# A change to a kernel

A Trainium2 kernel in raw Bass. Each change is traced through the code before it is run; then its result is given, and at the end why.

## The inputs

The reference program's inputs, by name, type and shape:

~~~text
L0_attn_x: float32 [8, 256, 128]
L0_attn_W_in: float32 [256, 128]
L0_attn_W_conv: float32 [128, 1, 4]
L0_attn_b_conv: float32 [128]
L0_attn_W_xproj: float32 [32, 128]
L0_attn_W_dt: float32 [128, 128]
L0_attn_b_dt: float32 [128]
L0_attn_A_log: float32 [128, 16]
L0_attn_ln_gamma: float32 [128]
L0_attn_ln_beta: float32 [128]
L0_attn_W_out: float32 [128, 128]
L0_attn_b_out: float32 [128]
L0_ffn_gate_w: float32 [8, 128]
L0_ffn_gate_up_w: float32 [8, 1024, 128]
L0_ffn_down_w: float32 [8, 128, 512]
~~~

## The kernel

This version passes the check below. Parts that the changes do not touch are left out, as marked.

~~~python
from contextlib import ExitStack
import concourse.bass as bass
from concourse import mybir
ALU = mybir.AluOpType
ACT = mybir.ActivationFunctionType
AX = mybir.AxisListType
F32 = mybir.dt.float32
F32R = mybir.dt.float32r
BF16 = mybir.dt.bfloat16
I32 = mybir.dt.int32
U32 = mybir.dt.uint32
P = 128
B, L, D = 8, 256, 128
T = B * L
C = T // P
GROUPS, GC = 4, C // 4
GT = GC * P
E, F, TOPK = 8, 512, 2
FC = F // P
# ... lines 20 to 27 stand in the diff
BLEN = L + PAD
EPS = 1e-5
BC_PARTS = 3
BCR = BC_PARTS * 2 * N
# ... lines 32 to 38 left out
V_BCONV, V_BDT, V_GAMMA, V_BETA, V_CONV = 0, 1, 2, 3, 4
V_ALOG = V_CONV + TAPS
V_COLS = V_ALOG + N
# ... lines 42 to 48 stand in the diff
            return ctx.enter_context(nc.sbuf_tensor(name, shape, dt))
        def sem(name):
            return ctx.enter_context(nc.semaphore(name))
        xn_dram = [nc.dram_tensor(f"xn_rows_{l}", (T, D), F32).ap() for l in range(2)]
        y_dram = [nc.dram_tensor(f"expert_rows_{l}", (TOPK * T, D), F32).ap() for l in range(2)]
        ps = ctx.enter_context(nc.psum_tensor("ps", [P, 8, 512], F32))
        consts = sb("consts", [P, K_COLS])
        vectors = sb("vectors", [P, V_COLS])
        mats = sb("mats", [P, M_COLS])
        ident = consts[:, K_IDENT:K_IDENT + P]
        tri_b = sb("tri_b", [P, P], BF16)
        ones_b = sb("ones_b", [P, P], BF16)
# ... lines 61 to 68 stand in the diff
        out_w = sb("out_w", [P, P])
        out_c = sb("out_c", [P, P])
        beta_b = sb("beta_b", [P, P])
        neg_a = sb("neg_a", [P, N])
        x = sb("x", [P, C, D])
        xn = sb("xn", [P, C, D])
        xnT = sb("xnT", [P, B, BLEN])
# ... lines 76 to 85 stand in the diff
        beats = shared[:, 0:C * E * E].rearrange("p (c e o) -> p c e o", c=C, e=E)
        rank = sb("rank", [P, C, E])
# ... lines 88 to 109 left out
        in_row = shared[:, at_row:at_tile].bitcast(BF16).rearrange("p (a j r) -> p a j r", a=2, j=JP)
        in_tile = shared[:, at_tile:at_ids].bitcast(BF16).rearrange("p (j t) -> p j t", j=J)
        ids_rhs = shared[:, at_ids:at_ids + J * NT].bitcast(BF16).rearrange("p (j v t) -> p j v t", j=J, v=2)
# ... lines 113 to 119 left out
        exp_i = sb("exp_i", [P, NT], I32)
        xg = sb("xg", [P, RING, D])
        xT_hi = sb("xT_hi", [P, RING, P], F32R)
# ... lines 123 to 130 stand in the diff
        gate = sb("gate", [P, T])
# ... lines 132 to 143 stand in the diff
        w_hi_done, w_lo_done = sem("w_hi_done"), sem("w_lo_done")
        dve_order, act_order, pool_order = sem("dve_order"), sem("act_order"), sem("pool_order")
# ... lines 146 to 152 stand in the diff
        picked_ready, prefix_ready = sem("picked_ready"), sem("prefix_ready")
        onehot_ready, onehot_used = sem("onehot_ready"), sem("onehot_used")
        ids_ready, index_ready = sem("ids_ready"), sem("index_ready")
        gathered = [sem(f"gathered_{r}") for r in range(RING)]
        scattered = [sem(f"scattered_{r}") for r in range(RING)]
        x_turned, xT_hi_done, xT_ready = sem("x_turned"), sem("xT_hi_done"), sem("xT_ready")
# ... lines 159 to 176 stand in the diff
        def batch_pair(q):
            return xnT[:, 2 * q:2 * q + 2, PAD:BLEN]
        def grp(g):
            return slice(g * GC, (g + 1) * GC)
        block = ctx.enter_context(nc.Block())
        @block.sync
        def _(sp):
            for g in range(GROUPS):
                sp.dma_start(x[:, grp(g), :], x_in[:, grp(g), :]).then_inc(x_loaded[g], 16)
# ... lines 186 to 188 left out
            sp.dma_start(vectors[:], vectors_in).then_inc(vectors_in_s, 16)
            for e in range(E):
                if e >= 2:
                    sp.wait_ge(w_hi_done, e - 1)
                    sp.wait_ge(w_lo_done, e - 1)
                sp.dma_start(staging[:, e % 2, :], experts_in[:, e, :]).then_inc(w_loaded[e % 2], 16)
            for l in range(2):
                rows = xn_dram[l].rearrange("(c p) d -> p c d", p=P)
                y_rows = y_dram[l].rearrange("(k c p) d -> p k c d", k=TOPK, p=P)
                for g in range(GROUPS):
                    sp.wait_ge(xn_ready, 2 * l * GROUPS + g + 1)
                    sp.dma_start(rows[:, grp(g), :], xn[:, grp(g), :]).then_inc(xn_stored[g], 16)
                for r in range(RING):
                    sp.wait_ge(scattered[r], 16 * (l + 1) * (NT // RING))
                for g in range(GROUPS):
                    if l or g == 3:
                        sp.wait_ge(x_moved, l * GROUPS + g - 2)
                    for k in range(TOPK):
                        sp.dma_start(ybuf[:, g % 3, k], y_rows[:, k, grp(g), :]).then_inc(y_loaded[g % 3], 16)
            for g in range(GROUPS):
                sp.wait_ge(x_moved, GROUPS + g + 1)
                sp.dma_start(out[:, grp(g), :], x[:, grp(g), :]).then_inc(stored, 16)
            sp.wait_ge(stored, 16 * GROUPS)
        @block.gpsimd
        def _(pool):
            order = [0]
            def chain(ins):
                order[0] += 1
                ins.then_inc(pool_order, 1)
                pool.wait_ge(pool_order, order[0])
            pool.memset(ones_b[:], 1.0)
# ... lines 220 to 229 stand in the diff
                    r = t % RING
                    if t >= RING:
                        pool.wait_ge(x_turned, t0 + t - RING + 1)
                    pool.indirect_dma_start(
                        out=xg[:, r, :], out_offset=None, in_=xn_dram[l],
                        in_offset=bass.IndirectOffsetOnAxis(ap=get_i[:, t:t + 1].bitcast(U32), axis=0),
                        bounds_check=T - 1, oob_is_err=False).then_inc(gathered[r], 16)
                def put(t):
                    pool.wait_ge(y_ready, t0 + t + 1)
                    pool.indirect_dma_start(
                        out=y_dram[l], in_=ysb[:, t % RING, :], in_offset=None,
                        out_offset=bass.IndirectOffsetOnAxis(ap=put_i[:, t:t + 1].bitcast(U32), axis=0),
                        bounds_check=TOPK * T - 1, oob_is_err=False).then_inc(scattered[t % RING], 16)
# ... lines 243 to 245 left out
                for t in range(RING):
                    get(t)
                for t in range(NT):
                    if t + RING < NT:
# ... lines 250 to 255 stand in the diff
                pool.wait_ge(cb_added, 1)
                for q in range(GROUPS):
                    cols = slice(q * GT, (q + 1) * GT)
                    pool.wait_ge(bc_rest_done, q + 1)
                    chain(pool.tensor_copy(bc[32:64, cols], bc_rest[32:64, :]))
                    pool.tensor_copy(bc[64:96, cols], bc_rest[64:96, :]).then_inc(bc_mid_done, 1)
                    pool.wait_ge(bc_mid_done, q + 1)
                    pool.tensor_tensor(bc[64:96, cols], bc_rest[64:96, :], bc[64:96, cols],
                                       ALU.subtract).then_inc(bc_ready, 1)
                    pool.wait_ge(bc_ready, q + 1)
                def step(k, n, ring_new):
                    pool.wait_ge(h_ready, k + 1)
# ... lines 268 to 297 stand in the diff
            order = [0]
# ... lines 299 to 347 stand in the diff
                    if q >= 2:
                        act.wait_ge(gate_ready, q - 1)
# ... lines 350 to 372 stand in the diff
                for n in range(N):
                    step(0, n, n < 2)
# ... lines 375 to 390 stand in the diff
            nc.scalar.copy(conv_w[:].rearrange("p a b -> p (a b)"), ps[:, 5, :]).then_inc(setup_copied, 1)
            act.wait_ge(setup_mm, 2)
            nc.scalar.copy(out_w[:], ps[:, 6, 0:P]).then_inc(setup_copied, 1)
            nc.scalar.activation(neg_a[:], vectors[:, V_ALOG:V_ALOG + N], ACT.Exp).then_inc(act_order, 1)
            order[0] += 1
            act.wait_ge(act_order, order[0])
            nc.scalar.mul(neg_a[:], neg_a[:], -1.0).then_inc(act_order, 1)
# ... lines 398 to 406 stand in the diff
            LNB = (0, 4, 4)
            def turn_group(s):
                for g in range(GROUPS):
                    pe.wait_ge(xn_ready, s * GROUPS + g + 1)
                    if g >= 2:
                        pe.wait_ge(xnT_ready, s * GROUPS + g - 1)
# ... lines 413 to 422 stand in the diff
                    for c in range(GC):
                        at = 2 * g + c // 2, PAD + (c % 2) * P
                        m = pe.matmul(ps[:, 2, (g * GC + c) * E:(g * GC + c + 1) * E],
# ... lines 426 to 441 left out
                    m.then_inc(onehot_used, 1)
            def ffn(l):
# ... lines 444 to 497 stand in the diff
                        pe.wait_ge(gate_ready, q - 1)
                    pe.wait_ge(xnT_ready, GROUPS + q + 1)
# ... lines 500 to 502 left out
                    pe.matmul(ps[:, 2 + q % 2, :], mats[:, M_INZ:M_INZ + D], batch_pair(q),
                              start=True, stop=True).then_inc(xz_done, 1)
                for q in range(GROUPS):
# ... lines 506 to 512 stand in the diff
                              start=True, stop=True).then_inc(proj_done, 1)
                def spread_bc(q, n, first):
                    k = q * N + n
                    if not first:
                        pe.wait_ge(bx_ready, k - 1)
                    pe.matmul(ps[:, n % 2, :], sel_b[0:BCR, n:n + 1].to_broadcast([BCR, P]),
                              bc[0:BCR, bass.ds(q * GT, GT)], start=True, stop=True).then_inc(b_spread, 1)
                    if not first:
                        pe.wait_ge(c_copied, k - 1)
                    pe.matmul(ps[:, 2 + n % 2, :], sel_b[0:BCR, N + n:N + n + 1].to_broadcast([BCR, P]),
                              bc[0:BCR, bass.ds(q * GT, GT)], start=True, stop=True).then_inc(c_spread, 1)
                def sum_states(q, n, first):
                    k = q * N + n
                    pe.wait_ge(hc_ready, k + 1)
                    if n == 0 and not first:
                        pe.wait_ge(yT_ready, q)
                    pe.matmul(ps[:, 6, :], ident, hc[:, n % 4, :], start=(n == 0), stop=(n == N - 1)
# ... lines 530 to 536 left out
                with pe.Fori(1, GROUPS - 1) as q:
# ... lines 538 to 544 left out
                for q in range(GROUPS):
# ... lines 546 to 548 left out
                    for c in range(GC):
                        m = pe.transpose(ps[:, q % 2, c * P:(c + 1) * P], xnT[:, 2 * q + c // 2, PAD + (c % 2) * P:PAD + (c % 2) * P + P], ident)
                    m.then_inc(y_turned, 1)
                    for c in range(GC):
# ... lines 553 to 558 stand in the diff
            pe.wait_ge(consts_ready, 1)
            for k in range(TAPS):
# ... lines 561 to 563 left out
            pe.matmul(ps[:, 7, 0:P], beta_b[:], mats[:, M_OUT:M_OUT + D], start=True, stop=True).then_inc(setup_mm, 1)
# ... lines 565 to 572 left out
        def _(dve):
            order = [0]
            def chain(ins):
# ... lines 576 to 587 stand in the diff
                chain(i)
                for c in range(GC):
                    i = dve.bn_aggr(mv[:, g * GC + c, :], stats[:, g * GC + c, :])
                chain(i)
                dve.tensor_scalar(var_e[:, grp(g)], mv[:, grp(g), 1], EPS, None, ALU.add).then_inc(ready_sem, 1)
            def normalise(s, arrive):
                for g in range(GROUPS + 1):
                    if g < GROUPS:
                        arrive(g)
# ... lines 597 to 603 stand in the diff
                            i = dve.tensor_scalar(xn[:, c, :], x[:, c, :], mv[:, c, 0:1], rstd[:, c:c + 1],
                                                  ALU.subtract, ALU.mult)
                        i.then_inc(xn_ready, 1)
            def route(l):
                dve.wait_ge(logits_ready, l + 1)
                chain(dve.tensor_copy(lg[:].rearrange("p c e -> p (c e)"), ps[:, 2, 0:C * E]))
                dve.memset(shared[:, 0:C * E * E].rearrange("p (c o) -> p c o", c=C)[:, :, 0:E * E:E + 1], 0.0)
# ... lines 611 to 617 left out
                chain(i)
                chain(dve.tensor_reduce(rank[:], beats[:], AX.X, ALU.add))
                dve.tensor_scalar(picked[:, 0:C, :], rank[:], 2.0, None, ALU.is_lt).then_inc(picked_ready, 1)
                dve.tensor_scalar(top[:, 0], rank[:], 0.0, None, ALU.is_equal)
                chain(dve.tensor_scalar(top[:, 1], rank[:], 1.0, None, ALU.is_equal))
                chain(dve.tensor_tensor(prod[:], top[:], spread(lg[:], 1, [P, TOPK, C, E]), ALU.mult))
                chain(dve.tensor_reduce(lsel[:], prod[:], AX.X, ALU.add))
                dve.tensor_tensor(ldiff[:], lsel[:, 1], lsel[:, 0], ALU.subtract).then_inc(ldiff_ready, 1)
                dve.wait_ge(prefix_ready, l + 1)
                counts = ps[:, 3, C * E:(C + 1) * E]
                chain(dve.tensor_tensor(over[:], spread(counts, 2, [P, E, C]),
                                        spread(consts[:, K_TILE:K_TILE + C], 1, [P, E, C]), ALU.is_gt))
                chain(dve.tensor_reduce(ntile[:], over[:], AX.X, ALU.add))
# ... lines 631 to 645 left out
                dve.tensor_tensor(ids_rhs[:, :, 0, :], in_tile[:],
                                  spread(consts[:, K_JP1:K_JP1 + J], 2, [P, J, NT]), ALU.mult)
                dve.tensor_scalar(ids_rhs[:, :, 1, :], in_tile[:], consts[:, K_P:K_P + 1], None, ALU.mult)
# ... lines 649 to 654 left out
                chain(dve.tensor_tensor(le_end[:], spread(iota[:, 0:NT], 2, [P, NT, E]),
                                        spread(tile_end[:], 1, [P, NT, E]), ALU.is_ge))
                chain(dve.tensor_reduce(exp_f[:], le_end[:], AX.X, ALU.add))
                dve.tensor_scalar(exp_i[:], exp_f[:], float(E - 1), None, ALU.min)
                dve.wait_ge(e2_ready, l + 1)
                chain(dve.tensor_scalar(den[:], e2[:], 1.0, None, ALU.add))
                chain(dve.reciprocal(den[:], den[:]))
                dve.tensor_scalar(half_w[:, 0], den[:], 0.5, None, ALU.mult)
                chain(dve.tensor_tensor(half_w[:, 1], den[:], e2[:], ALU.mult))
                chain(dve.tensor_scalar(half_w[:, 1], half_w[:, 1], 0.5, None, ALU.mult))
                dve.wait_ge(onehot_used, (l + 1) * GROUPS)
                chain(dve.tensor_copy(ids[:].rearrange("p v t -> p (v t)"), ps[:, 4, 0:2 * NT]))
                chain(dve.scalar_tensor_tensor(out=id128[:], in0=ids[:, 0], scalar=float(P), in1=ids[:, 1],
                                               op0=ALU.mult, op1=ALU.add))
                chain(dve.tensor_scalar(empty[:], id128[:], 1.0, float(TOPK * T + P), ALU.is_lt, ALU.mult))
                chain(dve.scalar_tensor_tensor(out=put_i[:], in0=empty[:], scalar=-float(P), in1=id128[:],
                                               op0=ALU.add, op1=ALU.add))
# ... lines 672 to 711 stand in the diff
                for k in range(TOPK):
                    for c in range(GC):
                        at = g * GC + c
                        i = dve.scalar_tensor_tensor(out=x[:, at, :], in0=ybuf[:, g % 3, k, c, :],
                                                     scalar=half_w[:, k, at:at + 1], in1=x[:, at, :],
                                                     op0=ALU.mult, op1=ALU.add)
                    if k == 0:
                        chain(i)
                i.then_inc(x_moved, 1)
                dve.wait_ge(x_moved, l * GROUPS + g + 1)
            def mamba():
                for q in range(GROUPS):
                    dve.wait_ge(silu_done, q + 1)
                    dve.tensor_tensor(gate[:, q * GT:(q + 1) * GT], ps[:, 2 + q % 2, :], silu[:, q % 2, :],
                                      ALU.mult).then_inc(gate_ready, 1)
                for q in range(GROUPS):
                    cols = slice(q * GT, (q + 1) * GT)
                    dve.wait_ge(bc_hi_done, q + 1)
                    if q:
                        dve.wait_ge(bc_ready, q)
                    dve.tensor_tensor(bc_rest[32:64, :], ps[32:64, 6 + q % 2, :], bc[32:64, cols], ALU.subtract)
# ... lines 733 to 742 stand in the diff
                    at = xnT[:, bass.ds(q * 2, 2), PAD:BLEN]
                    dve.tensor_tensor(at, ps[:, 6, :].rearrange("p (b t) -> p b t", b=2), at,
                                      ALU.add).then_inc(yT_ready, 1)
                def step(q, n, first):
                    k = q * N + n
                    dve.wait_ge(b_spread, k + 1)
                    dve.tensor_tensor(bx[:, n % 2, :], ps[:, n % 2, :], gate[:, bass.ds(q * GT, GT)],
# ... lines 750 to 760 stand in the diff
                for n in range(N):
                    step(0, n, n < 2)
                with dve.Fori(1, GROUPS) as q:
                    for n in range(N):
                        step(q, n, False)
                        if n == 2:
                            y_add(q - 1)
                y_add(GROUPS - 1)
                dve.wait_ge(cb_added, 1)
# ... lines 770 to 776 stand in the diff
                        i = dve.scalar_tensor_tensor(out=x[:, at, :], in0=ps[:, 2 + q % 2, c * P:(c + 1) * P],
                                                     scalar=rstd[:, at:at + 1], in1=x[:, at, :],
                                                     op0=ALU.mult, op1=ALU.add)
# ... lines 780 to 783 left out
            normalise(0, lambda g: dve.wait_ge(x_loaded[g], 16))
# ... lines 785 to 787 left out
            for k in range(TAPS):
                dve.tensor_scalar(conv_rows[:, k, :], mats[:, M_INX:M_INX + D], vectors[:, V_CONV + k:V_CONV + k + 1],
                                  None, ALU.mult)
            dve.tensor_scalar(out_g[:], mats[:, M_OUT:M_OUT + D], vectors[:, V_GAMMA:V_GAMMA + 1], None, ALU.mult)
            dve.tensor_copy(beta_b[:], vectors[:, V_BETA:V_BETA + 1].to_broadcast([P, P])).then_inc(consts_ready, 1)
            route(0)
            dve.wait_ge(setup_mm, 3)
            dve.tensor_tensor(out_c[:], ps[:, 7, 0:P], mats[:, M_BOUT:M_BOUT + D], ALU.add).then_inc(setup_copied, 1)
            ffn(0)
            normalise(1, lambda g: add_experts(0, g))
            mamba()
            normalise(2, lambda g: dve.wait_ge(out_added, g + 1))
# ... lines 800 to 843 left out
~~~

## The check

Each version is built for the chip and then run in the instruction-level simulator with its race detector on. The run must end, and the outputs must be finite and agree with the reference within bounds. A version can fail by a data race, a semaphore race, a deadlock, NaN or inf, wrong values, a read of memory that it has not written, or a refusal by the build. The simulator fills memory that was never written with NaN and refuses most reads of bytes that still belong to an earlier tile.

## Change 1, to the kernel above

~~~diff
--- before.py
+++ after.py
@@ -20,8 +20,10 @@
 J = TOPK * C
 NT = (T * TOPK - E) // P + E
 RING = 3
-LOOPS = (NT - RING) // RING
-WCOLS = 2 * F + FC * D
+HEAD = 5
+LOOPS = (NT - 1 - HEAD) // RING
+GU = 2 * F
+WCOLS = GU + FC * D
 N = 16
 TAPS = 4
 PAD = TAPS
@@ -42,7 +44,16 @@
 M_INX, M_INZ, M_DT, M_OUT, M_BOUT, M_BC = 0, D, 2 * D, 3 * D, 4 * D, 5 * D
 M_GATE = M_BC + BCR
 M_COLS = M_GATE + E
-assert (NT - RING) % RING == 0
+assert HEAD + LOOPS * RING == NT - 1
+def past(value):
+    return not isinstance(value, int) or value > 0
+def tile_steps(engine, step):
+    for i in range(1, HEAD):
+        step(i, i % RING)
+    with engine.Fori(0, LOOPS) as m:
+        for u in range(RING):
+            step(m * RING + (HEAD + u), (HEAD + u) % RING)
+    step(NT - 1, (NT - 1) % RING)
 def macaron_block(nc, x_in, experts_in, consts_in, vectors_in, mats_in, out):
     with ExitStack() as ctx:
         def sb(name, shape, dt=F32):
@@ -61,8 +72,10 @@
         sel_b = sb("sel_b", [P, 2 * N], BF16)
         ones_f = sb("ones_f", [P, E])
         staging = sb("staging", [P, 2, WCOLS])
-        w_hi = sb("w_hi", [P, E, WCOLS], F32R)
-        w_lo = sb("w_lo", [P, E, WCOLS], F32R)
+        w_hi = sb("w_hi", [P, E, GU], F32R)
+        w_lo = sb("w_lo", [P, E, GU], F32R)
+        w_down = sb("w_down", [P, E, FC, 2, D], F32R)
+        neg_half = sb("neg_half", [P, C])
         conv_rows = sb("conv_rows", [P, TAPS, P])
         conv_w = sb("conv_w", [P, TAPS, P])
         out_g = sb("out_g", [P, P])
@@ -76,10 +89,6 @@
         stats = sb("stats", [P, C, 6])
         mv = sb("mv", [P, C, 2])
         var_e = sb("var_e", [P, C])
-        ln_v = sb("ln_v", [P, C])
-        rstd0 = sb("rstd0", [P, C])
-        nt0 = sb("nt0", [P, C])
-        nt1 = sb("nt1", [P, C])
         rstd = sb("rstd", [P, C])
         lg = sb("lg", [P, C, E])
         shared = sb("shared", [P, max(8 * GT, C * E * E + (T // GROUPS) * TOPK + 3 * J * NT // 2)])
@@ -123,8 +132,9 @@
         xT_lo = sb("xT_lo", [P, RING, P], F32R)
         gelu = sb("gelu", [P, F])
         hact = sb("hact", [P, F])
-        hT_hi = sb("hT_hi", [P, F], F32R)
-        hT_lo = sb("hT_lo", [P, F], F32R)
+        hT_hi = sb("hT_hi", [P, RING, F], F32R)
+        hT_lo = sb("hT_lo", [P, RING, F], F32R)
+        ya = sb("ya", [P, D])
         ysb = sb("ysb", [P, RING, D])
         ybuf = staging[:].rearrange("p a b -> p (a b)")[:, 0:3 * 2 * GC * D].rearrange(
             "p (r k c d) -> p r k c d", r=3, k=TOPK, c=GC)
@@ -132,12 +142,12 @@
         delta = xn[:].rearrange("p c d -> p (c d)")
         hc = shared[:, 0:4 * GT].rearrange("p (r t) -> p r t", r=4)
         silu = shared[:, 4 * GT:6 * GT].rearrange("p (r t) -> p r t", r=2)
-        sp_a = shared[:, 6 * GT:7 * GT]
-        sp_e = shared[:, 7 * GT:8 * GT]
+        soft = shared[:, 0:4 * GT]
+        c_row = shared[:, 4 * GT:8 * GT].rearrange("p (r t) -> p r t", r=4)
         bc = sb("bc", [P, T], BF16)
         bc_rest = sb("bc_rest", [P, GT])
-        rings = staging[:].rearrange("p a b -> p (a b)")[:, 0:6 * GT].rearrange("p (w r t) -> p w r t", w=3, r=2)
-        c_row, bx, hs = rings[:, 0], rings[:, 1], rings[:, 2]
+        rings = staging[:].rearrange("p a b -> p (a b)")[:, 0:6 * GT].rearrange("p (r t) -> p r t", r=6)
+        bx, hs = rings[:, 0:2], rings[:, 2:6]
         consts_in_s, vectors_in_s, mats_in_s = sem("consts_loaded"), sem("vectors_loaded"), sem("mats_loaded")
         x_loaded = [sem(f"x_loaded_{g}") for g in range(GROUPS)]
         w_loaded = [sem(f"w_loaded_{i}") for i in range(2)]
@@ -146,7 +156,7 @@
         consts_ready = sem("consts_ready")
         setup_mm, setup_copied = sem("setup_mm"), sem("setup_copied")
         xnT_padded = sem("xnT_padded")
-        var_ready, rstd0_ready, xn_ready = sem("var_ready"), sem("rstd0_ready"), sem("xn_ready")
+        var_ready, rstd_ready, xn_ready = sem("var_ready"), sem("rstd_ready"), sem("xn_ready")
         xn_turned, xnT_ready = sem("xn_turned"), sem("xnT_ready")
         xn_stored = [sem(f"xn_stored_{g}") for g in range(GROUPS)]
         logits_ready, ldiff_ready, e2_ready = sem("logits_ready"), sem("ldiff_ready"), sem("e2_ready")
@@ -159,18 +169,19 @@
         gate_done, gelu_done = sem("gate_done"), sem("gelu_done")
         up_done, hact_done = sem("up_done"), sem("hact_done")
         h_turned, hT_hi_done, hT_ready = sem("h_turned"), sem("hT_hi_done"), sem("hT_ready")
-        down_done, y_ready = sem("down_done"), sem("y_ready")
+        down_done, ya_done, y_ready = sem("down_done"), sem("ya_done"), sem("y_ready")
         y_loaded = [sem(f"y_loaded_{i}") for i in range(3)]
         x_moved = sem("x_moved")
         xz_done, silu_done, gate_ready = sem("xz_done"), sem("silu_done"), sem("gate_ready")
         proj_done, abs_done, exp_done, log_done = sem("proj_done"), sem("abs_done"), sem("exp_done"), sem("log_done")
+        pos_done = sem("pos_done")
         dg_ready, bc_hi_done, bc_rest_done, bc_mid_done, bc_ready = (
             sem("dg_ready"), sem("bc_hi_done"), sem("bc_rest_done"), sem("bc_mid_done"), sem("bc_ready"))
         cb_added = sem("cb_added")
         b_spread, c_spread, c_copied, decay_ready = sem("b_spread"), sem("c_spread"), sem("c_copied"), sem("decay_ready")
         bx_ready, h_ready, hc_ready, hc_summed = sem("bx_ready"), sem("h_ready"), sem("hc_ready"), sem("hc_summed")
         yT_ready, y_turned, out_done, out_added = sem("yT_ready"), sem("y_turned"), sem("out_done"), sem("out_added")
-        yvar_ready, yrstd0_ready = sem("yvar_ready"), sem("yrstd0_ready")
+        yvar_ready, yrstd_ready = sem("yvar_ready"), sem("yrstd_ready")
         stored = sem("stored")
         def spread(ap, axis, shape):
             return ap.unsqueeze(axis).to_broadcast(shape)
@@ -220,10 +231,16 @@
             pool.memset(ones_f[:], 1.0)
             pool.memset(picked[:, C, :], 0.0)
             pool.memset(xnT[:, :, 0:PAD], 0.0).then_inc(xnT_padded, 1)
-            for e in range(E):
+            chain(pool.memset(neg_half[:], -0.5))
+            def rsqrt(g, source, value, done):
+                v = slice(g * GC, (g + 1) * GC)
+                pool.wait_ge(source, value)
+                pool.tensor_tensor(rstd[:, v], var_e[:, v], neg_half[:, v], ALU.pow).then_inc(done, 1)
+            def w_rest(e):
                 pool.wait_ge(w_hi_done, e + 1)
-                pool.tensor_tensor(w_lo[:, e, :], staging[:, e % 2, :], w_hi[:, e, :].bitcast(F32),
-                                   ALU.subtract).then_inc(w_lo_done, 1)
+                pool.tensor_tensor(w_lo[:, e, :], staging[:, e % 2, 0:GU], w_hi[:, e, :].bitcast(F32), ALU.subtract)
+                pool.tensor_tensor(w_down[:, e, :, 1, :], staging[:, e % 2, GU:WCOLS].rearrange("p (f d) -> p f d", f=FC),
+                                   w_down[:, e, :, 0, :].bitcast(F32), ALU.subtract).then_inc(w_lo_done, 1)
             def ffn(l):
                 t0 = l * NT
                 def get(t):
@@ -250,6 +267,8 @@
                         get(t + RING)
                     put(t)
             def mamba():
+                for g in range(GROUPS):
+                    rsqrt(g, var_ready, GROUPS + g + 1, rstd_ready)
                 pool.wait_ge(setup_copied, 3)
                 pool.wait_ge(xn_ready, 2 * GROUPS)
                 pool.tensor_tensor(x[:], x[:], spread(out_c[:], 1, [P, C, D]), ALU.add).then_inc(cb_added, 1)
@@ -268,30 +287,30 @@
                     pool.wait_ge(c_copied, k + 1)
                     if not ring_new:
                         pool.wait_ge(hc_summed, k - 3)
-                    pool.tensor_tensor(hc[:, n % 4, :], hs[:, n % 2, :], c_row[:, n % 2, :],
+                    pool.tensor_tensor(hc[:, n % 4, :], hs[:, n % 4, :], c_row[:, n % 4, :],
                                        ALU.mult).then_inc(hc_ready, 1)
                 for n in range(N):
                     step(n, n, n < 4)
                 with pool.Fori(1, GROUPS) as q:
                     for n in range(N):
                         step(q * N + n, n, False)
+            for g in range(GROUPS):
+                rsqrt(g, var_ready, g + 1, rstd_ready)
+            for e in range(E):
+                w_rest(e)
             ffn(0)
             mamba()
+            for g in range(GROUPS):
+                rsqrt(g, yvar_ready, g + 1, yrstd_ready)
+            for g in range(GROUPS):
+                rsqrt(g, var_ready, 2 * GROUPS + g + 1, rstd_ready)
             ffn(1)
         @block.scalar
         def _(act):
-            def normalise(s):
+            def copy_turned(s):
                 for g in range(GROUPS):
-                    v = slice(g * GC, (g + 1) * GC)
-                    act.wait_ge(var_ready, s * GROUPS + g + 1)
-                    nc.scalar.activation(ln_v[:, v], var_e[:, v], ACT.Ln).then_inc(act_order, 1)
-                    order[0] += 1
-                    act.wait_ge(act_order, order[0])
-                    nc.scalar.activation(rstd0[:, v], ln_v[:, v], ACT.Exp, scale=-0.5).then_inc(rstd0_ready, 1)
-                    if g >= 1:
-                        copy_turned(s, g - 1)
-                copy_turned(s, GROUPS - 1)
-            def copy_turned(s, g):
+                    copy_group(s, g)
+            def copy_group(s, g):
                 act.wait_ge(xn_turned, s * GROUPS + g + 1)
                 nc.scalar.copy(batch_pair(g), ps[:, LNB[s] + g % 2, :].rearrange("p (b t) -> p b t", b=2)
                                ).then_inc(xnT_ready, 1)
@@ -299,49 +318,47 @@
             LNB = (0, 4, 4)
             def split_weights(e):
                 act.wait_ge(w_loaded[e % 2], 16 * (e // 2 + 1))
-                nc.scalar.copy(w_hi[:, e, :], staging[:, e % 2, :]).then_inc(w_hi_done, 1)
+                nc.scalar.copy(w_hi[:, e, :], staging[:, e % 2, 0:GU])
+                nc.scalar.copy(w_down[:, e, :, 0, :], staging[:, e % 2, GU:WCOLS].rearrange("p (f d) -> p f d", f=FC)
+                               ).then_inc(w_hi_done, 1)
             def ffn(l):
                 t0 = l * NT
                 act.wait_ge(ldiff_ready, l + 1)
                 nc.scalar.activation(e2[:], ldiff[:], ACT.Exp).then_inc(e2_ready, 1)
-                def x_hi(t, r, first):
+                def x_hi(t, r):
                     act.wait_ge(x_turned, t0 + t + 1)
-                    if not first:
+                    if past(t0 + t - RING + 1):
                         act.wait_ge(up_done, t0 + t - RING + 1)
                     nc.scalar.copy(xT_hi[:, r, :], ps[:, 0, 0:P]).then_inc(xT_hi_done, 1)
-                def act_gelu(t, first):
+                def act_gelu(t):
                     act.wait_ge(gate_done, t0 + t + 1)
-                    if not first:
+                    if past(t0 + t):
                         act.wait_ge(hact_done, t0 + t)
                     nc.scalar.activation(gelu[:], ps[:, 1, :], ACT.Gelu).then_inc(gelu_done, 1)
-                def h_hi(t, first):
+                def h_hi(t, r):
                     act.wait_ge(h_turned, t0 + t + 1)
-                    if not first:
-                        act.wait_ge(down_done, t0 + t)
-                    nc.scalar.copy(hT_hi[:], ps[:, 3, :]).then_inc(hT_hi_done, 1)
-                def y_out(t, r, n, first):
+                    if past(t0 + t - RING + 1):
+                        act.wait_ge(down_done, t0 + t - RING + 1)
+                    nc.scalar.copy(hT_hi[:, r, :], ps[:, 3, :]).then_inc(hT_hi_done, 1)
+                def y_first(t):
                     act.wait_ge(down_done, t0 + t + 1)
-                    if not first:
-                        act.wait_ge(scattered[r], (l * (NT // RING) + n) * 16)
-                    nc.scalar.copy(ysb[:, r, :], ps[:, 4, 0:D]).then_inc(y_ready, 1)
-                x_hi(0, 0, l == 0)
-                act_gelu(0, l == 0)
-                x_hi(1, 1, l == 0)
-                def step(i, u, n, cold, last=False):
-                    h_hi(i - 1, cold and u == 0)
-                    act_gelu(i, False)
-                    if not last:
-                        x_hi(i + 1, (u + 2) % RING, cold and u == 0)
-                    y_out(i - 1, u, n, cold)
-                for u in range(RING):
-                    step(1 + u, u, 0, l == 0)
-                with act.Fori(1, LOOPS) as m:
-                    for u in range(RING):
-                        step(m * RING + (1 + u), u, m, False)
-                step(NT - 2, 0, LOOPS, False)
-                step(NT - 1, 1, LOOPS, False, last=True)
-                h_hi(NT - 1, False)
-                y_out(NT - 1, 2, LOOPS, False)
+                    if past(t0 + t):
+                        act.wait_ge(y_ready, t0 + t)
+                    nc.scalar.copy(ya[:], ps[:, 4, 0:D]).then_inc(ya_done, 1)
+                def step(i, r):
+                    h_hi(i - 1, (r - 1) % RING)
+                    act_gelu(i)
+                    if not (isinstance(i, int) and i == NT - 1):
+                        x_hi(i + 1, (r + 1) % RING)
+                    if not (isinstance(i, int) and i == 1):
+                        y_first(i - 2)
+                x_hi(0, 0)
+                act_gelu(0)
+                x_hi(1, 1)
+                tile_steps(act, step)
+                h_hi(NT - 1, (NT - 1) % RING)
+                y_first(NT - 2)
+                y_first(NT - 1)
             def mamba():
                 for q in range(GROUPS):
                     act.wait_ge(xz_done, q + 1)
@@ -350,23 +367,25 @@
                     nc.scalar.activation(silu[:, q % 2, :], ps[:, q % 2, :], ACT.Silu,
                                          bias=vectors[:, V_BCONV:V_BCONV + 1]).then_inc(silu_done, 1)
                 for q in range(GROUPS):
+                    cols = slice(q * GT, (q + 1) * GT)
                     act.wait_ge(proj_done, q + 1)
-                    if q >= 1:
-                        act.wait_ge(dg_ready, q)
-                    nc.scalar.activation(sp_a[:], ps[:, 4 + q % 2, :], ACT.Abs,
+                    nc.scalar.activation(soft[:, cols], ps[:, 4 + q % 2, :], ACT.Abs,
                                          bias=vectors[:, V_BDT:V_BDT + 1]).then_inc(abs_done, 1)
-                    nc.scalar.copy(bc[0:BCR, q * GT:(q + 1) * GT], ps[0:BCR, 6 + q % 2, :]).then_inc(bc_hi_done, 1)
-                    act.wait_ge(abs_done, q + 1)
-                    nc.scalar.activation(sp_e[:], sp_a[:], ACT.Exp, scale=-1.0).then_inc(exp_done, 1)
-                    act.wait_ge(exp_done, q + 1)
-                    nc.scalar.activation(sp_a[:], sp_e[:], ACT.Ln, bias=1.0).then_inc(log_done, 1)
+                    nc.scalar.copy(bc[0:BCR, cols], ps[0:BCR, 6 + q % 2, :]).then_inc(bc_hi_done, 1)
+                act.wait_ge(abs_done, GROUPS)
+                nc.scalar.activation(soft, soft, ACT.Exp, scale=-1.0).then_inc(exp_done, 1)
+                act.wait_ge(exp_done, 1)
+                for q in range(GROUPS):
+                    cols = slice(q * GT, (q + 1) * GT)
+                    nc.scalar.activation(soft[:, cols], soft[:, cols], ACT.Ln, bias=1.0).then_inc(log_done, 1)
                 def step(q, n, first):
                     k = q * N + n
                     if not first:
                         act.wait_ge(h_ready, k - 1)
-                        act.wait_ge(hc_ready, k - 1)
+                        if past(k - 3):
+                            act.wait_ge(hc_ready, k - 3)
                     act.wait_ge(c_spread, k + 1)
-                    nc.scalar.copy(c_row[:, n % 2, :], ps[:, 2 + n % 2, :]).then_inc(c_copied, 1)
+                    nc.scalar.copy(c_row[:, n % 4, :], ps[:, 2 + n % 2, :]).then_inc(c_copied, 1)
                     nc.scalar.activation(ps[:, 4 + n % 2, :], delta[:, bass.ds(q * GT, GT)], ACT.Exp,
                                          scale=neg_a[:, n:n + 1]).then_inc(decay_ready, 1)
                 act.wait_ge(dg_ready, GROUPS)
@@ -375,16 +394,9 @@
                 with act.Fori(1, GROUPS) as q:
                     for n in range(N):
                         step(q, n, False)
-                for q in range(GROUPS):
-                    v = slice(q * GC, (q + 1) * GC)
-                    act.wait_ge(yvar_ready, q + 1)
-                    nc.scalar.activation(ln_v[:, v], var_e[:, v], ACT.Ln).then_inc(act_order, 1)
-                    order[0] += 1
-                    act.wait_ge(act_order, order[0])
-                    nc.scalar.activation(rstd0[:, v], ln_v[:, v], ACT.Exp, scale=-0.5).then_inc(yrstd0_ready, 1)
             split_weights(0)
             split_weights(1)
-            normalise(0)
+            copy_turned(0)
             for e in range(2, E):
                 split_weights(e)
             act.wait_ge(setup_mm, 1)
@@ -398,9 +410,9 @@
             order[0] += 1
             act.wait_ge(act_order, order[0])
             ffn(0)
-            normalise(1)
+            copy_turned(1)
             mamba()
-            normalise(2)
+            copy_turned(2)
             ffn(1)
         @block.tensor
         def _(pe):
@@ -413,10 +425,12 @@
                     for c in range(GC):
                         t = pe.transpose(ps[:, LNB[s] + g % 2, c * P:(c + 1) * P], xn[:, g * GC + c, :], ident)
                     t.then_inc(xn_turned, 1)
-            def split_product(acc, x_hi, x_lo, w_cols, first, last):
-                pe.matmul(acc, x_hi, w_hi[:].rearrange("p e w -> p (e w)")[:, w_cols], start=first, stop=False)
-                pe.matmul(acc, x_hi, w_lo[:].rearrange("p e w -> p (e w)")[:, w_cols], start=False, stop=False)
-                return pe.matmul(acc, x_lo, w_hi[:].rearrange("p e w -> p (e w)")[:, w_cols], start=False, stop=last)
+            gu_hi, gu_lo = (w[:].rearrange("p e w -> p (e w)") for w in (w_hi, w_lo))
+            dn_hi_lo = w_down[:].rearrange("p e f s d -> p (e f s d)")
+            def split_product(acc, x_hi, x_lo, w_cols):
+                pe.matmul(acc, x_hi, gu_hi[:, w_cols], start=True, stop=False)
+                pe.matmul(acc, x_hi, gu_lo[:, w_cols], start=False, stop=False)
+                return pe.matmul(acc, x_lo, gu_hi[:, w_cols], start=False, stop=True)
             def route(l):
                 for g in range(GROUPS):
                     pe.wait_ge(xnT_ready, 2 * l * GROUPS + g + 1)
@@ -444,54 +458,75 @@
                 t0 = l * NT
                 def turn_x(t, r, n):
                     pe.wait_ge(gathered[r], (l * (NT // RING) + n + 1) * 16)
-                    pe.wait_ge(xT_ready, t0 + t)
+                    if past(t0 + t):
+                        pe.wait_ge(xT_ready, t0 + t)
                     pe.transpose(ps[:, 0, 0:P], xg[:, r, :], ident).then_inc(x_turned, 1)
-                def gate_p(t, r, w0):
+                def gate_p(t, r):
                     pe.wait_ge(xT_ready, t0 + t + 1)
-                    pe.wait_ge(gelu_done, t0 + t)
-                    split_product(ps[:, 1, :], xT_hi[:, r, :], xT_lo[:, r, :], bass.ds(w0, F),
-                                  True, True).then_inc(gate_done, 1)
-                def up_p(t, r, w0):
-                    pe.wait_ge(hact_done, t0 + t)
-                    split_product(ps[:, 2, :], xT_hi[:, r, :], xT_lo[:, r, :], bass.ds(w0 + F, F),
-                                  True, True).then_inc(up_done, 1)
+                    if past(t0 + t):
+                        pe.wait_ge(gelu_done, t0 + t)
+                    split_product(ps[:, 1, :], xT_hi[:, r, :], xT_lo[:, r, :],
+                                  bass.ds(expert(r) * GU, F)).then_inc(gate_done, 1)
+                def up_p(t, r):
+                    if past(t0 + t):
+                        pe.wait_ge(hact_done, t0 + t)
+                    split_product(ps[:, 2, :], xT_hi[:, r, :], xT_lo[:, r, :],
+                                  bass.ds(expert(r) * GU + F, F)).then_inc(up_done, 1)
                 def turn_h(t):
                     pe.wait_ge(hact_done, t0 + t + 1)
-                    pe.wait_ge(hT_ready, t0 + t)
+                    if past(t0 + t):
+                        pe.wait_ge(hT_ready, t0 + t)
                     for f in range(FC):
                         m = pe.transpose(ps[:, 3, f * P:(f + 1) * P], hact[:, f * P:(f + 1) * P], ident)
                     m.then_inc(h_turned, 1)
-                def down_p(t, w0):
+                def down_p(t, r):
                     pe.wait_ge(hT_ready, t0 + t + 1)
-                    pe.wait_ge(y_ready, t0 + t)
+                    if past(t0 + t):
+                        pe.wait_ge(y_ready, t0 + t)
                     for f in range(FC):
-                        m = split_product(ps[:, 4, 0:D], hT_hi[:, f * P:(f + 1) * P], hT_lo[:, f * P:(f + 1) * P],
-                                          bass.ds(w0 + (2 * F + f * D), D), f == 0, f == FC - 1)
+                        w = expert(r) * (2 * FC * D) + 2 * f * D
+                        pe.matmul(ps[:, 4, 0:2 * D], hT_hi[:, r, f * P:(f + 1) * P], dn_hi_lo[:, bass.ds(w, 2 * D)],
+                                  start=(f == 0), stop=False, skip_group_check=True)
+                        m = pe.matmul(ps[:, 4, 0:D], hT_lo[:, r, f * P:(f + 1) * P], dn_hi_lo[:, bass.ds(w, D)],
+                                      start=False, stop=(f == FC - 1), skip_group_check=True)
                     m.then_inc(down_done, 1)
-                def weights_of(t):
-                    return pe.value_load(exp_i[0:1, bass.ds(t, 1)], min_val=0, max_val=E - 1) * WCOLS
+                def read_expert(t, r):
+                    pe.reg_load(expert_reg[r], exp_i[0:1, bass.ds(t, 1)])
+                def expert(r):
+                    return pe.snap(expert_reg[r], min_val=0, max_val=E - 1)
                 pe.wait_ge(index_ready, l + 1)
                 pe.wait_ge(w_lo_done, E)
-                w0 = weights_of(0)
+                read_expert(0, 0)
+                read_expert(1, 1)
                 turn_x(0, 0, 0)
-                gate_p(0, 0, w0)
-                up_p(0, 0, w0)
+                gate_p(0, 0)
+                up_p(0, 0)
                 turn_x(1, 1, 0)
-                def step(i, u, n_next, last=False):
-                    before, w = weights_of(i - 1), weights_of(i)
+                def step(i, r):
                     turn_h(i - 1)
-                    gate_p(i, (u + 1) % RING, w)
-                    up_p(i, (u + 1) % RING, w)
-                    if not last:
-                        turn_x(i + 1, (u + 2) % RING, n_next)
-                    down_p(i - 1, before)
+                    gate_p(i, r)
+                    up_p(i, r)
+                    after, before = (r + 1) % RING, (r + 1) % RING
+                    if not (isinstance(i, int) and i == NT - 1):
+                        n = (i + 1) // RING if isinstance(i, int) else turns_before(i, r)
+                        turn_x(i + 1, after, n)
+                    if not (isinstance(i, int) and i == 1):
+                        down_p(i - 2, before)
+                    if not (isinstance(i, int) and i == NT - 1):
+                        read_expert(i + 1, after)
+                def turns_before(i, r):
+                    return loop_m[0] + (HEAD + (r - HEAD) % RING + 1) // RING
+                loop_m = [None]
+                for i in range(1, HEAD):
+                    step(i, i % RING)
                 with pe.Fori(0, LOOPS) as m:
+                    loop_m[0] = m
                     for u in range(RING):
-                        step(m * RING + (1 + u), u, m + (u + 2) // RING)
-                step(NT - 2, 0, LOOPS)
-                step(NT - 1, 1, 0, last=True)
+                        step(m * RING + (HEAD + u), (HEAD + u) % RING)
+                step(NT - 1, (NT - 1) % RING)
                 turn_h(NT - 1)
-                down_p(NT - 1, weights_of(NT - 1))
+                down_p(NT - 2, (NT - 2) % RING)
+                down_p(NT - 1, (NT - 1) % RING)
             def mamba():
                 for q in range(GROUPS):
                     if q >= 2:
@@ -506,7 +541,7 @@
                     cols = slice(q * GT, (q + 1) * GT)
                     pe.wait_ge(gate_ready, q + 1)
                     if q >= 2:
-                        pe.wait_ge(dg_ready, q - 1)
+                        pe.wait_ge(pos_done, q - 1)
                         pe.wait_ge(bc_rest_done, q - 1)
                     pe.matmul(ps[:, 4 + q % 2, :], mats[:, M_DT:M_DT + D], gate[:, cols], start=True, stop=True)
                     pe.matmul(ps[0:BCR, 6 + q % 2, :], mats[:, M_BC:M_BC + BCR], gate[:, cols],
@@ -553,6 +588,7 @@
                         m = pe.matmul(ps[:, 2 + q % 2, c * P:(c + 1) * P], xnT[:, 2 * q + c // 2, PAD + (c % 2) * P:PAD + (c % 2) * P + P],
                                       out_w[:], start=True, stop=True)
                     m.then_inc(out_done, 1)
+            expert_reg = [pe.alloc_register(f"expert_{r}") for r in range(RING)]
             pe.wait_ge(consts_in_s, 16)
             turn_group(0)
             pe.wait_ge(mats_in_s, 16)
@@ -576,12 +612,6 @@
                 order[0] += 1
                 ins.then_inc(dve_order, 1)
                 dve.wait_ge(dve_order, order[0])
-            def refine(v, ready_sem, value):
-                dve.wait_ge(ready_sem, value)
-                chain(dve.tensor_tensor(nt0[:, v], var_e[:, v], rstd0[:, v], ALU.mult))
-                chain(dve.tensor_tensor(nt1[:, v], nt0[:, v], rstd0[:, v], ALU.mult))
-                chain(dve.tensor_scalar(nt0[:, v], nt1[:, v], -0.5, 1.5, ALU.mult, ALU.add))
-                chain(dve.tensor_tensor(rstd[:, v], nt0[:, v], rstd0[:, v], ALU.mult))
             def statistics(rows, g, ready_sem):
                 for c in range(GC):
                     i = dve.bn_stats(stats[:, g * GC + c, :], rows(c))
@@ -597,7 +627,7 @@
                         statistics(lambda c: x[:, g * GC + c, :], g, var_ready)
                     if g >= 1:
                         h = g - 1
-                        refine(grp(h), rstd0_ready, s * GROUPS + h + 1)
+                        dve.wait_ge(rstd_ready, s * GROUPS + h + 1)
                         if s:
                             dve.wait_ge(xn_stored[h], 16)
                         for c in range(h * GC, (h + 1) * GC):
@@ -672,40 +702,49 @@
                 dve.tensor_scalar(get_i[:], put_i[:], T - 1, None, ALU.bitwise_and).then_inc(index_ready, 1)
             def ffn(l):
                 t0 = l * NT
-                def x_lo(t, r, first):
+                def x_lo(t, r):
                     dve.wait_ge(xT_hi_done, t0 + t + 1)
-                    if not first:
+                    if past(t0 + t - RING + 1):
                         dve.wait_ge(up_done, t0 + t - RING + 1)
                     dve.tensor_tensor(xT_lo[:, r, :], ps[:, 0, 0:P], xT_hi[:, r, :].bitcast(F32),
                                       ALU.subtract).then_inc(xT_ready, 1)
-                def h_act(t, first):
+                def h_act(t):
                     dve.wait_ge(up_done, t0 + t + 1)
                     dve.wait_ge(gelu_done, t0 + t + 1)
-                    if not first:
+                    if past(t0 + t):
                         dve.wait_ge(h_turned, t0 + t)
                     dve.tensor_tensor(hact[:], ps[:, 2, :], gelu[:], ALU.mult).then_inc(hact_done, 1)
-                def h_lo(t, first):
+                def h_lo(t, r):
                     dve.wait_ge(hT_hi_done, t0 + t + 1)
-                    if not first:
-                        dve.wait_ge(down_done, t0 + t)
-                    dve.tensor_tensor(hT_lo[:], ps[:, 3, :], hT_hi[:].bitcast(F32),
+                    if past(t0 + t - RING + 1):
+                        dve.wait_ge(down_done, t0 + t - RING + 1)
+                    dve.tensor_tensor(hT_lo[:, r, :], ps[:, 3, :], hT_hi[:, r, :].bitcast(F32),
                                       ALU.subtract).then_inc(hT_ready, 1)
-                x_lo(0, 0, l == 0)
-                h_act(0, l == 0)
-                x_lo(1, 1, l == 0)
-                def step(i, u, cold, last=False):
-                    h_lo(i - 1, cold and u == 0)
-                    h_act(i, False)
-                    if not last:
-                        x_lo(i + 1, (u + 2) % RING, cold and u == 0)
-                for u in range(RING):
-                    step(1 + u, u, l == 0)
-                with dve.Fori(1, LOOPS) as m:
+                def y_sum(t, r, n):
+                    dve.wait_ge(ya_done, t0 + t + 1)
+                    if past(l * (NT // RING) + n):
+                        dve.wait_ge(scattered[r], (l * (NT // RING) + n) * 16)
+                    dve.tensor_tensor(ysb[:, r, :], ps[:, 4, D:2 * D], ya[:], ALU.add).then_inc(y_ready, 1)
+                def step(i, r, m=None):
+                    h_lo(i - 1, (r - 1) % RING)
+                    h_act(i)
+                    if not (isinstance(i, int) and i == NT - 1):
+                        x_lo(i + 1, (r + 1) % RING)
+                    if not (isinstance(i, int) and i == 1):
+                        n = (i - 2) // RING if m is None else m + (HEAD + (r - HEAD) % RING - 2) // RING
+                        y_sum(i - 2, (r - 2) % RING, n)
+                x_lo(0, 0)
+                h_act(0)
+                x_lo(1, 1)
+                for i in range(1, HEAD):
+                    step(i, i % RING)
+                with dve.Fori(0, LOOPS) as m:
                     for u in range(RING):
-                        step(m * RING + (1 + u), u, False)
-                step(NT - 2, 0, False)
-                step(NT - 1, 1, False, last=True)
-                h_lo(NT - 1, False)
+                        step(m * RING + (HEAD + u), (HEAD + u) % RING, m)
+                step(NT - 1, (NT - 1) % RING)
+                h_lo(NT - 1, (NT - 1) % RING)
+                y_sum(NT - 2, (NT - 2) % RING, (NT - 2) // RING)
+                y_sum(NT - 1, (NT - 1) % RING, (NT - 1) // RING)
             def add_experts(l, g):
                 loads = sum(1 for i in range(l * GROUPS + g + 1) if i % GROUPS % 3 == g % 3)
                 dve.wait_ge(y_loaded[g % 3], 16 * TOPK * loads)
@@ -733,10 +772,12 @@
                     dve.tensor_tensor(bc_rest[64:96, :], ps[64:96, 6 + q % 2, :], bc[64:96, cols],
                                       ALU.subtract).then_inc(bc_rest_done, 1)
                     dve.wait_ge(abs_done, q + 1)
-                    chain(dve.tensor_scalar(delta[:, cols], ps[:, 4 + q % 2, :], vectors[:, V_BDT:V_BDT + 1], 0.0,
-                                            ALU.add, ALU.max))
+                    dve.tensor_scalar(delta[:, cols], ps[:, 4 + q % 2, :], vectors[:, V_BDT:V_BDT + 1], 0.0,
+                                      ALU.add, ALU.max).then_inc(pos_done, 1)
+                for q in range(GROUPS):
+                    cols = slice(q * GT, (q + 1) * GT)
                     dve.wait_ge(log_done, q + 1)
-                    chain(dve.tensor_tensor(delta[:, cols], delta[:, cols], sp_a[:], ALU.add))
+                    chain(dve.tensor_tensor(delta[:, cols], delta[:, cols], soft[:, cols], ALU.add))
                     dve.tensor_tensor(gate[:, cols], gate[:, cols], delta[:, cols], ALU.mult).then_inc(dg_ready, 1)
                 def y_add(q):
                     dve.wait_ge(hc_summed, (q + 1) * N)
@@ -750,11 +791,11 @@
                                       ALU.mult).then_inc(bx_ready, 1)
                     dve.wait_ge(bx_ready, k + 1)
                     dve.wait_ge(decay_ready, k + 1)
-                    if not first:
-                        dve.wait_ge(hc_ready, k - 1)
+                    if not first and past(k - 3):
+                        dve.wait_ge(hc_ready, k - 3)
                     for b in range(2):
                         t = slice(b * L, (b + 1) * L)
-                        i = dve.tensor_tensor_scan(hs[:, n % 2, t], ps[:, 4 + n % 2, t], bx[:, n % 2, t], 0.0,
+                        i = dve.tensor_tensor_scan(hs[:, n % 4, t], ps[:, 4 + n % 2, t], bx[:, n % 2, t], 0.0,
                                                    ALU.mult, ALU.add)
                     i.then_inc(h_ready, 1)
                 dve.wait_ge(dg_ready, GROUPS)
@@ -770,7 +811,7 @@
                 for q in range(GROUPS):
                     dve.wait_ge(y_turned, q + 1)
                     statistics(lambda c: ps[:, q % 2, c * P:(c + 1) * P], q, yvar_ready)
-                    refine(grp(q), yrstd0_ready, q + 1)
+                    dve.wait_ge(yrstd_ready, q + 1)
                     dve.wait_ge(out_done, q + 1)
                     for c in range(GC):
                         at = q * GC + c
~~~

### Trace

1. Hunks, in order.
 - Constants: HEAD=5, LOOPS, GU; `past` and `tile_steps` helpers.
 - Weights: `w_hi`/`w_lo` shrink to GU columns; new `w_down` holds hi and lo side by side; new `neg_half`; `ln_v`, `rstd0`, `nt0`, `nt1` go.
 - `hT_hi`/`hT_lo` become rings of 3; new `ya`.
 - Aliases: `soft` is shared 0:4GT, `c_row` is shared 4GT:8GT, `bx` 2 slots and `hs` 4 slots in staging.
 - Semaphores: `rstd_ready`, `yrstd_ready`, `ya_done`, `pos_done`.
 - Pool: `rsqrt` with `ALU.pow`, `w_rest`, `hs`/`c_row` indexed `n % 4`.
 - ACT: no Ln/Exp for rstd; `y_first` replaces `y_out`; softplus is batched.
 - PE: 256-column down product in bank 4, one tile later; `expert_reg` registers.
 - DVE: `y_sum` writes `ysb`; softplus in two loops; `refine` goes.

2. Constants. T=2048, so NT = 4088//128 + 8 = 31+8 = 39. LOOPS = (39-1-5)//3 = 11, and 5+33 = 38 = NT-1, so the assert holds. Steps 1..4, 5..37 and 38 cover every tile after tile 0 once. In the loop `i = 3m+5+u` with slot `(5+u)%3`, which is i%3.

3. Counts inside the loop. `turns_before` gives m + (6+u)//3 = m+2 for u=0,1,2; the tile is i+1 = 3m+6+u, whose quotient is m+2. `y_sum` uses m + (3+u)//3 = m+1 for tile 3m+3+u, also right. Its wait `scattered[r] >= (13l+n)*16` covers exactly the previous users of that `ysb` slot. With l=0, n=0 it is skipped, as it should be.

4. Could the later `down_p` deadlock? PE step i runs turn_h(i-1), gate(i), up(i), turn_x(i+1), down(i-2). At i=2, turn_x(3) needs get(3), and Pool issues get(3) before put(0); put(0) needs y_ready 1, from y_sum(0) after down(0). At middle i=20, get(21) follows put(17), which needs y_ready 18; y_sum(17) is in DVE step 19, down(17) in PE step 19. At the end down(37) and down(38) follow turn_h(38); ACT and DVE end with y_first and y_sum of 37 and 38. down(38) waits y_ready for 38 sums, which y_sum(37) gives. Every wait points to an earlier point.

5. Rings. `h_hi(t)` and `h_lo(t)` wait `down_done >= t0+t-2`, so tile t-3 is finished in that slot. ACT step i needs down_done i-3, reached in PE step i-2. Bank 3 is rewritten only after `hT_ready`, which follows both readers. `hact` is held by h_turned, `gelu` by hact_done.

6. Bank 4. The hi matmul with `start=(f == 0)` writes columns 0:256. The Trainium skill's PSUM page says first_mm clears written bits over the whole bank; here that is the first matmul of the tile, so nothing live is cleared. hT_lo adds hi weights onto 0:128. Thus 0:D holds hi·hi+lo·hi and D:2D holds hi·lo; their sum is the former product. Do ACT and DVE meet in the bank? `y_first` signals ya_done, and `y_sum` waits it; PE returns only after y_ready. `ya` is overwritten only after y_ready t. The stop flag never marks D:2D, but the same page says last_mm has no effect, and `skip_group_check` is passed.

7. Weight layout. Offset `expert*1024 + 2*f*128` matches `[e][f][s][d]`; gate/up offset is expert*1024 (+512). Staging columns GU + f*D agree with the old `2 * F + f * D`. `w_rest` writes lo after w_hi_done, raised by the second ACT copy; ScalarE is strict FIFO, so the first copy precedes it. The count on `w_lo_done` sits on the second Pool op, and each core takes its share in order, so the first is covered.

8. Registers. Is an expert overwritten while needed? `read_expert(i+1)` loads slot (i+1)%3 = (i-2)%3, placed after down_p(i-2) issued its snaps. Step 37 loads 38 into slot 2, step 36 loads 37 into slot 1, and the tail uses 1 and 2. Each `expert(r)` snaps afresh, so no stale value passes through the loop. The register budget is not printed.

9. rstd. Pool waits var_ready 4s+g+1, reads `var_e` and `neg_half` (chained memset), writes `rstd`, and signals; DVE waits. The s=1 Pool part stands after ffn(0), before any mamba wait; yvar then s=2 come before ffn(1), the order in which DVE raises them. DVE's earlier readers of `rstd` precede the statistics that raise the semaphore, with chained waits between. All operands are SBUF; the input is variance plus 1e-5, so the power is finite. The skill does not say whether GpSimd takes pow.

10. Softplus. `abs_done` counts 4, then Exp in place, then Ln per q. PE reuses bank 4+q%2 after pos_done q-1, and that op waited abs_done, so both readers are done. Removed `chain` on the delta write: is delta read back too early? For q=0 the second loop's add follows bc_hi_done 3, which follows proj 3, which waited pos_done 1. For q=1 the same runs through proj 4 and pos_done 2. For q=2 and q=3 nothing external waits, but the chained add of q=0 follows both writes on DVE, and its wait passes before their reads. This closes the suspicion.

11. Aliases. `soft` overlaps `hc`: Pool writes hc after h_ready, itself after dg_ready 4, after all soft reads. `c_row` overlaps `silu`: ACT's first c_row write waits dg_ready 4, and the silu readers are earlier DVE ops. staging is 2*1536 = 3072 = 6*512, so the six slots fit exactly; ybuf of l=0 was read before, and its l=1 loads wait the scatters of l=1.

12. Scan rings. Step k overwrites `hs` and `c_row` slot k%4, last read in step k-4; both writers wait hc_ready k-3. For k=2,3 `past` skips, with no prior tenant. Decay banks still wait h_ready k-1, and `bx` keeps two slots, reused on DVE behind its own `bx_ready` waits.

13. Space. The weights stay at 98,304 B; hT adds 8,192 B, ya 512, neg_half 64, minus 256 removed: about 8.5 KB. The total cannot be formed because several tiles are left out; the visible sum, near 198 KB, stays below 208 KiB.

14. No step reached a failure. The riskiest new access is the unchained `delta` read-back, closed by the chained q=0 add and by pos_done through `proj_done`. Remaining doubt lies with GpSimd pow, registers and unseen space. The forecast is that it passes.

Verdict before the run: it passes the check (chance of passing: 77 in 100).

### Result

The version passed the check.

## Why change 1 passed

A near version failed with a data race:

~~~text
RaceCondition: Single-core race (core 0)
READ(neg_half) without proper synchronization with prior op WRITE(neg_half) which is Pool instruction #9, but this READ is only synchronized with Pool instructions through #4.
Prior Instruction I-137 :  PL Memset out=[dt.float32@neg_half_set:[[16, 128], [1, 16]]] mode=Const constant=3204448256 
Current Instruction I-139 :  PL TensorTensor wait:S[var_ready]>=1 out=[dt.float32@rstd_set:[[16, 128], [1, 4]]] in=[dt.float32@var_e_set:[[16, 128], [1, 4]], dt.float32@neg_half_set:[[16, 128], [1, 4]]] op=AluOpType.pow  update:S[rstd_ready]++1
~~~

From that version to this one:

~~~diff
--- before.py
+++ after.py
@@ -232,5 +232,5 @@
             pool.memset(picked[:, C, :], 0.0)
             pool.memset(xnT[:, :, 0:PAD], 0.0).then_inc(xnT_padded, 1)
-            pool.memset(neg_half[:], -0.5)
+            chain(pool.memset(neg_half[:], -0.5))
             def rsqrt(g, source, value, done):
                 v = slice(g * GC, (g + 1) * GC)
~~~

The weakest place is the start of the Pool program. The change adds `neg_half`, which Pool fills with `memset` and then reads as the exponent in `rsqrt`. The only wait inside `rsqrt` is `pool.wait_ge(source, value)`, on `var_ready` here (on `yvar_ready` in one later call). That semaphore is raised by the Vector engine after it writes `var_e`, so it orders `var_e` but says nothing about the Pool memset.

The line that closes the gap is `chain(pool.memset(neg_half[:], -0.5))`. `chain` adds `then_inc(pool_order, 1)` and has Pool wait for that count before going on, so every later `rsqrt` follows the finished fill.

The near version differs only in lacking `chain`. Its message names the pair: I-137, the memset (Pool instruction #9, constant 3204448256, the bits of -0.5), and I-139, the `pow` that waits `var_ready` >= 1. The read is synchronized with Pool only through #4. The rule, from the message, is that program order on Pool does not count as synchronization for a read of an earlier Pool write. The earlier kernel had no `neg_half`, so nothing there needed this wait.

The trace in hindsight. The forecast was right. Step 9 decided it: `neg_half` "(chained memset)" is the closing fact, though only in passing. Step 14 ranks the `delta` read-back as riskiest; the near run shows `neg_half` was the access one call away from a race. Step 13's "near 198 KB" is a sum of visible tiles only: the printed ones come to about 196 KiB without `consts`, whose width is left out, so it does not bound the total. The growth recounts: 8,192 + 512 + 64 - 256 = 8,512 bytes. The recounts of tiles (39), trips (11), wait counts and staging (3,072 columns) hold. The pass settles the open doubts on `ALU.pow` on Pool, the three registers and the space for the build and simulator; a chip was not run.

To carry over. When a change adds a constant that Pool fills and Pool later reads, check that a wait that covers the fill, or an explicit drain, stands between them; a wait on another engine's semaphore does not by itself order the fill.
